# A change to a kernel

A Trainium2 kernel in raw Bass. Each change is traced through the code before it is run; then its result is given, and at the end why.

## The inputs

From the reference program:

~~~python
kernel_name = 'mk_gnn_preln_d4_gnn_r8_69f7ee'
~~~

The reference program's inputs, by name, type and shape:

~~~text
x: float32 [12500, 64]
src: int32 [200000]
dst: int32 [200000]
edge_attr_16: float32 [200000, 16]
edge_type_8: int32 [200000]
edge_weight: float32 [200000]
edge_weight1: float32 [200000, 1]
node_type_4: int32 [12500]
L0_gnn_Wk: float32 [4, 64, 64]
L0_gnn_Wq: float32 [4, 64, 64]
L0_gnn_Wv: float32 [4, 64, 64]
L0_gnn_Wa: float32 [4, 64, 64]
L0_gnn_rel_att: float32 [4, 8, 16, 16]
L0_gnn_rel_msg: float32 [4, 8, 16, 16]
L0_gnn_rel_pri: float32 [4, 8]
L1_gnn_Wa: float32 [64, 64]
L1_gnn_att_w: float32 [128, 1]
L1_gnn_Wg: float32 [64, 64]
L1_gnn_gate_w: float32 [192, 1]
L2_gnn_coeff: float32 [64, 4]
L3_gnn_W1: float32 [144, 64]
L3_gnn_b1: float32 [64]
L3_gnn_W2: float32 [144, 64]
L3_gnn_b2: float32 [64]
L3_gnn_W3: float32 [144, 64]
L3_gnn_b3: float32 [64]
~~~

## The kernel

This version passes the check below. Parts that the changes do not touch are left out, as marked.

~~~python
from contextlib import ExitStack
import numpy as np
import concourse.bass as bass
from concourse import mybir
ALU = mybir.AluOpType
ACT = mybir.ActivationFunctionType
AX = mybir.AxisListType.X
F32 = mybir.dt.float32
BF16 = mybir.dt.bfloat16
F16 = mybir.dt.float16
I32 = mybir.dt.int32
U32 = mybir.dt.uint32
P = 128
N = 12500
E = 200000
D = 64
H = 4
# ... lines 18 to 21 left out
T = -(-N // P)
NP = T * P
REST = N - (P - 1) * T
assert 0 < REST < T
# ... lines 26 to 30 left out
assert NC * C == J
EP = P * J
LAST = E - (P - 1) * J
assert NC % 2 == 0 and 0 < LAST < J and T % 2 == 0
# ... lines 35 to 38 left out
assert T % GRP == 0
GROUPS = T // GRP
LNG = 8
LNGS = -(-T // LNG)
HOT = GROUPS * P // 2
# ... lines 44 to 46 left out
RING = 28
STEP = 4
SHARE = 5
assert STAT <= P and J % STEP == 0 and RING % STEP == 0
EVEN = 112
BIG = 1e30
EPS = 1e-5
ROUND = float(3 * 2 ** 22)
R0 = D + 2 * H
R1 = D + 3 + D
# ... lines 57 to 66 stand in the diff
JP = SEGS * SEG
PART = 1569
PARTS = 8
assert PART * PARTS > P * T and 2 * (SEGS + 1) <= 512
def wait(eng, sem, value):
    if isinstance(value, int) and value <= 0:
        return
    eng.wait_ge(sem, value)
    if not isinstance(value, int) and eng is CARRIER.get("sync"):
        eng.sem_inc(CARRIER["passed"], 1)
# ... lines 77 to 84 left out
def sl(i, scale, offset, size):
    start = i * scale + offset
    return slice(start, start + size) if isinstance(start, int) else bass.ds(start, size)
# ... lines 88 to 91 left out
def alloc(nc, ctx):
    g = Gnn()
    def sb(name, shape, dt=F32):
        return ctx.enter_context(nc.sbuf_tensor(name, shape, dt))
# ... lines 96 to 104 left out
    g.first = sb("first", [P, 1], I32)
# ... lines 106 to 110 left out
    g.ident = sb("ident", [P, P])
# ... lines 112 to 115 left out
    g.Wkv = sb("Wkv", [P, 2, P])
# ... lines 117 to 124 left out
    g.Wt = sb("Wt", [P, 3, D])
# ... lines 126 to 129 left out
    def new_pool_sem(name):
        made.append(ctx.enter_context(nc.semaphore(f"pool{len(made)}_{name}")))
# ... lines 132 to 147 left out
def new_sem(nc, ctx, name):
    handle = ctx.enter_context(nc.semaphore(name))
    LAYER.append(handle)
    return handle
def pool_sem(g, name):
    return g.new_pool_sem(name)
# ... lines 154 to 161 left out
def view(g, at, *shape, dt=F32):
    n = int(np.prod(shape))
    if dt in (BF16, F16):
        ap = g.arena[:, at:at + -(-n // 2)].bitcast(dt)[:, 0:n]
        end = at + -(-n // 2)
    else:
        ap = g.arena[:, at:at + n]
        end = at + n
        if dt != F32:
            ap = ap.bitcast(dt)
    assert end <= ARENA, end
    if len(shape) == 2:
        ap = ap.rearrange("p (a b) -> p a b", b=shape[1])
    if len(shape) == 3:
        ap = ap.rearrange("p (a b c) -> p a b c", b=shape[1], c=shape[2])
    return ap, end
def kept_dst(g):
    return view(g, ARENA - JP, JP, dt=I32)[0]
def rows_of(flat, first, last):
    return flat[first * J:last * J].rearrange("(p j) -> p j", j=J)
NORM_OPS = 8
def norm_buffers(g, at):
    xs, at = view(g, at, GRP, D)
    mean, at = view(g, at, GRP)
    var, at = view(g, at, GRP)
    return (xs, mean, var), at
def norm_cols(nc, dve, g, i, bufs, s_n, s_root):
    v = nc.vector
    xs, mean, var = bufs
    cols, full = sl(i, GRP, 0, GRP), [P, GRP, D]
    done = lambda n: dve.wait_ge(s_n, i * NORM_OPS + n)
    v.tensor_scalar(xs, g.X[:, cols, :], 1.0 / D, None, ALU.mult).then_inc(s_n, 1)
    done(1)
    v.tensor_reduce(mean, xs, AX, ALU.add).then_inc(s_n, 1)
    done(2)
    v.tensor_tensor(g.H[:, cols, :], g.X[:, cols, :], mean.unsqueeze(2).to_broadcast(full), ALU.subtract)\
     .then_inc(s_n, 1)
    done(3)
    v.tensor_tensor(xs, g.H[:, cols, :], g.H[:, cols, :], ALU.mult).then_inc(s_n, 1)
    done(4)
    v.tensor_reduce(var, xs, AX, ALU.add).then_inc(s_n, 1)
    done(5)
# ... lines 204 to 206 left out
    done(7)
# ... lines 208 to 212 left out
def first_phase(nc, ctx, g, a):
    sem = lambda n: new_sem(nc, ctx, "fp_" + n)
    s_pad, s_din, s_xin, s_ein, s_w, s_wlate, s_wconv, s_zero = map(sem, (
# ... lines 216 to 220 left out
    s_n, s_root, s_hm, s_tr, s_ht, s_kv, s_kvc, s_q, s_tab, s_tca, s_qdone = map(sem, (
        "norm", "root", "masked", "turned", "turned_copied", "kv", "kv_copied", "q_copied", "tab", "tab_copied", "q_stored"))
    s_start, s_look, s_d, s_one = map(sem, ("starts", "ends_stored", "d", "types"))
    s_win = pool_sem(g, "windows")
    s_lkd = pool_sem(g, "looked")
    s_scat = pool_sem(g, "scattered")
# ... lines 227 to 229 left out
    assert GROUP % 2 == 0 and 0 < TAIL <= GROUP
# ... lines 231 to 238 left out
    assert AHEAD + FILLED * GROUP == BLANKS and FILLED < MIDDLE + 2
    S1 = SEGS + 1
    at = 0
    q, at = view(g, at, T, D)
    sq = q
    hm, at = view(g, at, GROUP, NT * D)
    ht, kv, tb = ([None] * 2 for _ in range(3))
    for b in range(2):
        ht[b], at = view(g, at, 2 * P)
        kv[b], at = view(g, at, P)
        tb[b], at = view(g, at, ET, 2 * D)
    zeros, at = view(g, at, J)
    prev, at = view(g, at, 1, dt=I32)
    ty, at = view(g, at, T, dt=I32)
    tyf, at = view(g, at, T)
    att, at = view(g, at, ET, D)
    attT, at = view(g, at, ET, D)
    pri, at = view(g, at, ET)
    waT, at = view(g, at, 2 * D)
    vecs, at = view(g, at, 8)
    a2cols, at = view(g, at, P)
    steps_at = at
    steps, at = view(g, at, PART * PARTS, dt=BF16)
    iota_i, at = view(g, at, PART, dt=I32)
    iota_h, at = view(g, at, PART, dt=F16)
# ... lines 264 to 266 left out
    begin_i, at = view(g, at, PARTS, dt=I32)
    begin, at = view(g, at, PARTS)
    heads, at = view(g, at, 1)
    limits, at = view(g, at, PARTS)
    bits, at = view(g, at, SEGS, dt=I32)
    samp, at = view(g, at, 2, S1, dt=BF16)
    delta, at = view(g, at, 2, S1, dt=BF16)
    dm, at = view(g, at, P)
    dm_b, at = view(g, at, P, dt=BF16)
    node_i, at = view(g, at, T1, dt=I32)
    node, at = view(g, at, T1)
    row, at = view(g, at, T1)
    inner_seg, at = view(g, at, T1)
    seg_i, at = view(g, at, T1, dt=I32)
    position, at = view(g, at, T1)
    part_i, at = view(g, at, 1, dt=I32)
    part, at = view(g, at, 1)
    look, at = view(g, at, 1, dt=I32)
    f, at = view(g, at, 8)
    dst_all = kept_dst(g)
    dst = dst_all[:, 0:J]
    assert at <= ARENA - JP, at
    window, over = view(g, steps_at, T1, SEG, dt=I32)
    window_l, over = view(g, over, T1, SEG, dt=BF16)
    assert over <= steps_at + PART * PARTS // 2
    src, idx8 = g.src[:, :], g.spread[:, :].bitcast(I32)
    mean, var, rstd, ends, start, has = (g.small[:, k, :] for k in (0, 1, 2, 3, 6, 7))
# ... lines 294 to 296 left out
    last = slice(P - 1, P)
    with ExitStack() as inner:
        bank = lambda n: inner.enter_context(nc.psum_tensor("fp_" + n, [P, 512], F32))
        ps_t = bank("turn")
        ps_k = [bank(f"kv{b}") for b in range(2)]
        ps_b = [[bank(f"tab{b}{k}") for k in range(2)] for b in range(2)]
        ps_s = bank("samples")
# ... lines 304 to 308 left out
        def _(sp):
            def load(out, in_, signal, slow=False):
                sp.dma_start(out, in_, allow_slow_non_contiguous=slow).then_inc(signal, 16)
            def edges_in(buf, flat, signal):
                load(buf[0:EVEN, :], rows_of(flat, 0, EVEN), signal)
                load(buf[EVEN:P - 1, :], rows_of(flat, EVEN, P - 1), signal)
                load(buf[last, 0:LAST], flat[(P - 1) * J:E].rearrange("(a j) -> a j", a=1), signal)
# ... lines 316 to 318 left out
            for p0, p1 in ((0, EVEN), (EVEN, P - 1)):
                load(g.X[p0:p1, :, :], a["x"][p0 * T:p1 * T, :].rearrange("(p t) f -> p t f", t=T), s_xin)
                load(ty[p0:p1, :], a["node_type_4"][p0 * T:p1 * T].rearrange("(p t) -> p t", t=T), s_xin)
            load(g.X[last, 0:REST, :], a["x"][(P - 1) * T:N, :].rearrange("(a t) f -> a t f", a=1), s_xin)
            load(ty[last, 0:REST], a["node_type_4"][(P - 1) * T:N].rearrange("(a t) -> a t", a=1), s_xin)
# ... lines 324 to 326 left out
            load(prev[1:P, :], a["dst"][0:(P - 1) * J].rearrange("(p j) -> p j", j=J)[:, J - 1:J], s_ein, slow=True)
# ... lines 328 to 337 left out
            for n in range(AHEAD):
                blank(slice(n, n + 1))
# ... lines 340 to 349 left out
            with sp.Fori(1, FILLED) as i:
                body(i, GROUP, filling=True)
            with sp.Fori(FILLED, MIDDLE + 2) as i:
                body(i, GROUP)
            for k in range(3):
                wk = a[f"L3_gnn_W{k + 1}"]
                load(g.Wz[0:D, k, :], wk[0:D, :], s_wconv)
                load(g.Wt[0:D, k, :], wk[D:2 * D, :], s_wconv)
                to = g.Wz if k else g.Wt
                load(to[D:D + ED, k, :], wk[2 * D:2 * D + ED, :], s_wconv)
                load(to[D + ED:K17, k, :], a[f"L3_gnn_b{k + 1}"].rearrange("(a f) -> a f", a=1), s_wconv)
            wait(sp, s_start, 2)
            sp.dma_start(g.end_tab.rearrange("(p t) a -> p (t a)", t=T), g.end_i[:, :]).then_inc(s_look, 16)
            with sp.Fori(MIDDLE + 2, PAIRS - 1) as i:
                body(i, GROUP)
            body(PAIRS - 1, TAIL)
            wait(sp, s_look, 16)
            wait(sp, s_wconv, 16 * 12)
            wait(sp, s_qdone, 16 * PAIRS)
            for b in range(2):
                wait(sp, s_st[b], 16 * (T // 2))
        @block.gpsimd
        def _(pool):
            pool.memset(g.ident[:, :], 0.0).then_inc(s_const, 1)
            pool.iota(iota_i, pattern=[[1, PART]], base=0, channel_multiplier=0).then_inc(s_const, 1)
            pool.iota(begin_i, pattern=[[PART, PARTS]], base=0, channel_multiplier=0).then_inc(s_const, 1)
# ... lines 376 to 378 left out
            pool.affine_select(out=g.ident[:, :], in_=g.ident[:, :], compare_op=ALU.not_equal, fill=1.0,
                               base=0, pattern=[[-1, P]], channel_multiplier=1).then_inc(s_const, 1)
            pool.wait_ge(s_const, 6)
            pool.affine_select(out=dm, in_=g.ident[:, :], compare_op=ALU.not_equal, fill=-1.0,
# ... lines 383 to 391 left out
            for t in range(T):
                if t == GROUP * (MIDDLE + 2):
                    pool.wait_ge(s_look, 16)
                    pool.indirect_dma_start(out=look, out_offset=None, in_=g.end_tab,
                                            in_offset=bass.IndirectOffsetOnAxis(ap=g.first[:, 0:1].bitcast(U32), axis=0))\
# ... lines 397 to 402 left out
        def _(act):
            def load(out, in_, signal=s_w, slow=False):
                act.dma_start(out, in_, allow_slow_non_contiguous=slow).then_inc(signal, 16)
            for k in range(NT):
                r = slice(k % 2 * D, k % 2 * D + D)
                load(g.Wkv[r, k // 2, 0:D], a["L0_gnn_Wk"][k])
                load(g.Wkv[r, k // 2, D:P], a["L0_gnn_Wv"][k])
                load(g.Wq[r, k // 2, :], a["L0_gnn_Wq"][k])
            act.wait_ge(s_pad, 2)
            for h in range(H):
                r = slice(h * HS, h * HS + HS)
                load(att[r, :, h * HS:h * HS + HS], a["L0_gnn_rel_att"][h].rearrange("t d o -> d t o"))
                load(g.Wrel[D + h * HS:D + h * HS + HS, :, D + h * HS:D + h * HS + HS],
                     a["L0_gnn_rel_msg"][h].rearrange("t d o -> d t o"))
                load(pri[r, :], a["L0_gnn_rel_pri"][h:h + 1, :].to_broadcast([HS, ET]))
            for k in range(NT):
                for half in (slice(0, D), slice(D, P)):
                    load(g.Wout[half, k * D:k * D + D], a["L0_gnn_Wa"][k], s_wlate)
            gw = a["L1_gnn_gate_w"]
            for r in (slice(0, D), slice(D, P)):
                load(g.W1[r, 0:D], a["L1_gnn_Wa"], s_wlate)
                load(g.W1[r, D:2 * D], a["L1_gnn_Wg"], s_wlate)
                load(g.W1[r, 2 * D + 1:2 * D + 2], gw[2 * D:3 * D, :], s_wlate)
                load(g.W1[r, 2 * D + 3:2 * D + 4], gw[0:D, :], s_wlate)
            load(vecs[0:D, 0:1], a["L1_gnn_att_w"][0:D, :], s_wlate)
            load(vecs[0:D, 1:2], a["L1_gnn_att_w"][D:2 * D, :], s_wlate)
            load(g.w2row[:, :], gw[D:2 * D, :].rearrange("d one -> one d").to_broadcast([P, D]), s_wlate, slow=True)
# ... lines 430 to 432 left out
            root(0, slice(0, EARLY))
            def copy_turned(i, x):
                act.wait_ge(s_tr, i * GROUP + (x + 1))
                wait(act, s_kv, i * GROUP + (x - 1))
                nc.scalar.copy(ht[x % 2], ps_t[:, 0:2 * P]).then_inc(s_ht, 1)
            def copy_kv(i, x):
# ... lines 439 to 441 left out
                nc.scalar.copy(kv[b], ps_k[b][:, 0:P]).then_inc(s_kvc, 1)
                nc.scalar.copy(q[:, sl(i, GROUP, x, 1), :].rearrange("p a f -> p (a f)"), ps_k[b][:, P:P + D])\
                  .then_inc(s_q, 1)
            def copy_tab(i, x):
# ... lines 446 to 448 left out
                for k in range(2):
                    ins = nc.scalar.copy(tb[b][:, :, k * D:k * D + D], ps_b[b][k][:, :].rearrange("p (e c) -> p e c", c=D))
# ... lines 451 to 461 left out
            root(1, slice(EARLY, T))
# ... lines 463 to 466 left out
        def _(pe):
# ... lines 468 to 472 left out
            for n, ts in enumerate(RUNS):
                wait(pe, s_less, n - 1)
                for slot, t in enumerate(ts):
# ... lines 476 to 480 left out
            for t in range(ET):
                ins = nc.tensor.transpose(ps_att[0:D, t, :], att[0:D, t, :], g.ident[0:D, 0:D])
# ... lines 483 to 487 left out
            def turn(i, x):
# ... lines 489 to 491 left out
                for k in range(2):
                    ins = nc.tensor.transpose(ps_t[:, k * P:k * P + P], hm[:, x, 2 * k * D:2 * k * D + 2 * D],
                                              g.ident[:, :])
                ins.then_inc(s_tr, 1)
            def project(i, x):
# ... lines 497 to 500 left out
                for k in range(2):
                    nc.tensor.matmul(ps_k[b][:, 0:P], g.Wkv[:, k, :], ht[b][:, k * P:k * P + P],
                                     start=(k == 0), stop=(k == 1))
                for k in range(2):
                    ins = nc.tensor.matmul(ps_k[b][:, P:P + D], ht[b][:, k * P:k * P + P], g.Wq[:, k, :],
                                           start=(k == 0), stop=(k == 1))
                ins.then_inc(s_kv, 1)
            def relate(i, x):
# ... lines 509 to 511 left out
                for k in range(2):
                    r = slice(k * D, k * D + D)
# ... lines 514 to 533 left out
            nc.tensor.transpose(ps_w[:, 0:P], g.allT[:, :], g.ident[:, :])
            nc.tensor.transpose(ps_w[0:D, P:P + D], g.W1[0:D, 0:D], g.ident[0:D, 0:D]).then_inc(s_late, 1)
# ... lines 536 to 540 left out
        def _(dve):
# ... lines 542 to 562 left out
            v.tensor_copy(g.first[:, :], dst[:, 0:1])
# ... lines 564 to 584 left out
            for n, ts in enumerate(RUNS):
# ... lines 586 to 638 left out
            early, rest = slice(0, EARLY), slice(EARLY, T)
# ... lines 640 to 682 left out
            v.tensor_scalar(ends, position[:, 1:T1], 1.0 + EP, None, ALU.subtract).then_inc(s_d, 1)
# ... lines 684 to 688 left out
            v.tensor_tensor(ends, ends, has, ALU.mult)
# ... lines 690 to 692 left out
            v.tensor_scalar(g.end_i[:, :], ends, float(EP), None, ALU.add).then_inc(s_start, 1)
# ... lines 694 to 733 left out
def to_psum(nc, act, copies, s_flags):
    for to, of in copies:
        ins = nc.scalar.copy(to, of)
    ins.then_inc(s_flags, 1)
def attention_edges_phase(nc, ctx, g):
    sem = lambda n: new_sem(nc, ctx, "ae_" + n)
# ... lines 740 to 743 left out
    s_gath = [pool_sem(g, f"gathered{b}") for b in range(2)]
    s_first = pool_sem(g, "first")
    s_flags, s_den = sem("flags"), sem("weights")
    at = 0
# ... lines 748 to 750 left out
    qin, at = view(g, at, C, D)
    out, at = view(g, at, C, R0)
    qt, at = view(g, at, D, C1)
    mix, at = view(g, at, D, C1)
    a_, at = view(g, at, C, H)
    args_flat, at = view(g, at, 2 * C1 * H)
    args = args_flat.rearrange("p (a b h) -> p a b h", a=2, h=H)
    wts, at = view(g, at, C, H)
    ends, at = view(g, at, 2, 2 * H)
# ... lines 760 to 762 left out
    with nc.psum_tensor("ae_keep", [P, HF * C1], F32) as keep, nc.psum_tensor("ae_work", [P, HF * C1], F32) as work, \
            nc.psum_tensor("ae_prob", [P, C, H], F32) as prob_t, nc.Block() as block:
# ... lines 765 to 768 left out
        def _(pool):
            pool.indirect_dma_start(out=mix[:, :, :].rearrange("p f j -> p (f j)")[:, 0:D], out_offset=None, in_=g.q_tab,
                                    in_offset=bass.IndirectOffsetOnAxis(ap=g.first[:, 0:1].bitcast(U32), axis=0))\
# ... lines 772 to 785 left out
        def _(act):
            def take(c):
                cols = slice(c * C, c * C + C)
                wait(act, s_prod, 2 * c)
                nc.scalar.copy(keeps[:, :, 1:C1], g.keep[:, cols].unsqueeze(1).to_broadcast([P, HF, C])).then_inc(s_flags, 1)
                act.wait_ge(s_qin, 16 * (c + 1))
                nc.scalar.copy(qt[:, :, 1:C1], qin.rearrange("p j f -> p f j")).then_inc(s_qt, 1)
# ... lines 793 to 798 left out
            for c in range(NC):
# ... lines 800 to 808 left out
                nc.scalar.copy(mix[:, :, 0], mix[:, :, C]).then_inc(s_chained, 1)
                nc.scalar.copy(out[:, :, 0:D].rearrange("p j f -> p f j"), mix[:, :, 1:C1]).then_inc(s_copied, 1)
        @block.vector
        def _(dve):
# ... lines 813 to 815 left out
            v.memset(ends[:, 1, 0:H], 0.0)
            v.memset(ends[:, 1, H:2 * H], -BIG).then_inc(s_init, 1)
# ... lines 818 to 885 left out
def carry_phase(nc, ctx, g, tag, rows, width, last, soft, peak=None):
    sem = lambda n: new_sem(nc, ctx, tag + "_" + n)
    s_v, s_pe, s_a, s_put = map(sem, ("v", "pe", "a", "put"))
    s_row = pool_sem(g, "fixed_rows")
    at = ARENA - 13 * (P + 2)
    bufs = []
    for _ in range(11):
        x, at = view(g, at, P + 1)
        bufs.append(x)
    rep, carry_m, carry_s, decay, own, own_s, back_m, back_s, top, row_rep, peak_carry = bufs
    row, _ = view(g, ARENA - 13 * (P + 2) - 140, width)
    with nc.psum_tensor(tag + "_t", [P, 512], F32) as ps, nc.psum_tensor(tag + "_b", [P, 512], F32) as pb, \
            nc.Block() as block:
        first, count = soft[0:2]
# ... lines 900 to 917 left out
        def _(pe):
# ... lines 919 to 921 left out
            if group2:
                k0, k = group2
                nc.tensor.transpose(ps[0:k, 2 * P:3 * P], last[:, k0:k0 + k], g.ident[:, :]).then_inc(s_pe, 1)
            else:
                nc.tensor.transpose(ps[0:count, 2 * P:3 * P], last[:, 0:count], g.ident[:, :]).then_inc(s_pe, 1)
# ... lines 927 to 986 left out
def attention_end_phase(nc, ctx, g, agg):
    sem = lambda n: new_sem(nc, ctx, "ao_" + n)
    s_v, s_msg, s_tr, s_ht, s_mm, s_x = map(sem, ("v", "messages", "turned", "turned_copied", "multiplied", "x"))
# ... lines 990 to 993 left out
    s_end = [pool_sem(g, f"ends{n}") for n in range(GROUPS)]
    g.s_scattered = pool_sem(g, "scattered")
    W = 132
    HALF = GRP // 2
    at = T * R0
    sel, at = view(g, at, GRP, NT * D)
    ht, rows, msg = ([None] * 2 for _ in range(3))
    for b in range(2):
        ht[b], at = view(g, at, P)
        rows[b], at = view(g, at, GRP, W)
        msg[b], at = view(g, at, GRP, D)
    den, at = view(g, at, GRP, H)
    upd, at = view(g, at, GRP, D)
    dots, at = view(g, at, GRP, D)
    norm, at = norm_buffers(g, at)
# ... lines 1009 to 1016 left out
    with ExitStack() as inner:
        bank = lambda n: inner.enter_context(nc.psum_tensor("ao_" + n, [P, 512], F32))
        ps_t = [bank(f"t{b}") for b in range(2)]
        ps_o = [[bank(f"o{b}{z}") for z in range(2)] for b in range(2)]
# ... lines 1021 to 1023 left out
        def _(pool):
            for i in range(GROUPS):
                for t in range(i * GRP, i * GRP + GRP):
                    at = bass.IndirectOffsetOnAxis(ap=g.end_i[:, t:t + 1].bitcast(U32), axis=0)
                    pool.indirect_dma_start(out=agg[:, t, :], out_offset=None, in_=g.rows0, in_offset=at)\
                        .then_inc(s_end[i], 16)
# ... lines 1030 to 1047 left out
        def _(dve):
            v = nc.vector
            def take(i):
                cols = slice(i * GRP, i * GRP + GRP)
                dve.wait_ge(s_end[i], 16 * GRP)
# ... lines 1053 to 1062 left out
            def give(i):
                cols = slice(i * GRP, i * GRP + GRP)
                for z, ys in enumerate(TWOS):
                    dve.wait_ge(s_mm, i * HALF + ys[-1] + 1)
                    k = len(ys)
                    for b in range(2):
                        tiles = slice(2 * ys[0] + b, 2 * ys[-1] + b + 1, 2)
# ... lines 1070 to 1098 left out
        def _(act):
            def copy_turned(n):
                act.wait_ge(s_tr, n + 1)
                nc.scalar.copy(ht[n % 2], ps_t[n % 2][:, 0:P]).then_inc(s_ht, 1)
# ... lines 1103 to 1130 left out
        def _(pe):
            def turn(n, pair):
                wait(pe, s_ht, n - 1)
                nc.tensor.transpose(ps_t[n % 2][:, 0:P], pair, g.ident[:, :]).then_inc(s_tr, 1)
# ... lines 1135 to 1173 left out
def turn_pairs(pe, act, i, turn, multiply, copy, s_ready, s_tr, s_ht, s_mm, free=False):
    n = GRP // 2
    if act is not None:
        for y in range(n):
# ... lines 1178 to 1180 left out
            copy(y).then_inc(s_ht, 1)
# ... lines 1182 to 1193 left out
def gated_edges_phase(nc, ctx, g):
    sem = lambda n: new_sem(nc, ctx, "ge_" + n)
# ... lines 1196 to 1199 left out
    s_gath = [pool_sem(g, f"gathered{b}") for b in range(2)]
    at = 0
    rin = [None] * 2
    for b in range(2):
        rin[b], at = view(g, at, C, G1)
    out, at = view(g, at, C, R1)
    peak, at = view(g, at, D, C1)
    mix, at = view(g, at, D, C1)
    e, at = view(g, at, C)
    u, at = view(g, at, C)
    args, at = view(g, at, 2, C1)
    wts, at = view(g, at, C)
    ends, at = view(g, at, 2, 3)
    DEN, U, M, GM = D, D + 1, D + 2, D + 3
    s_flags, s_den = sem("flags"), sem("weights")
    s_first, s_sin, s_spread = pool_sem(g, "first"), sem("spread_in"), sem("spread")
    fv, at = view(g, at, 1)
    dest = g.rows1[0:EP, :].rearrange("(p j) f -> p j f", p=P)
    with nc.psum_tensor("ge_pen", [P, HF * C1], F32) as pen_flat, nc.psum_tensor("ge_decay", [P, HF * C1], F32) as decay_flat, \
            nc.psum_tensor("ge_small", [P, 2, C], F32) as few, nc.Block() as block:
# ... lines 1220 to 1238 left out
        def _(act):
            act.wait_ge(s_init, 1)
            for c in range(NC):
# ... lines 1242 to 1244 left out
                nc.scalar.copy(pre, g.pre[:, cols]).then_inc(s_flags, 1)
# ... lines 1246 to 1250 left out
                nc.scalar.copy(peak[:, :, 0], peak[:, :, C])
                nc.scalar.copy(mix[:, :, 0], mix[:, :, C]).then_inc(s_chained, 1)
                nc.scalar.copy(out[:, :, GM:R1].rearrange("p j f -> p f j"), peak[:, :, 1:C1])
                nc.scalar.copy(out[:, :, 0:D].rearrange("p j f -> p f j"), mix[:, :, 1:C1]).then_inc(s_copied, 1)
        @block.vector
        def _(dve):
# ... lines 1257 to 1261 left out
            v.memset(ends[:, 1, 0:2], 0.0)
            v.memset(ends[:, 1, 2:3], -BIG).then_inc(s_init, 1)
# ... lines 1264 to 1270 left out
            for c in range(NC):
                b = c % 2
                r, cols = rin[b], slice(c * C, c * C + C)
                old = ends[:, 1 - b, :]
# ... lines 1275 to 1322 left out
def gated_end_phase(nc, ctx, g, a, agg):
    sem = lambda n: new_sem(nc, ctx, "po_" + n)
    s_v, s_a, s_n, s_root, s_g, s_gsum = map(sem, ("v", "a", "norm", "root", "g", "g_sums"))
    s_pad, s_load, s_tabd, s_sin, s_w, s_prep = map(sem, ("pad", "load", "tabd", "spread_in", "w", "prepared"))
# ... lines 1327 to 1332 left out
    s_end = [pool_sem(g, f"ends{n}") for n in range(GROUPS)]
    s_scat, s_first = pool_sem(g, "scattered"), pool_sem(g, "first")
    full = [P, GRP, D]
    OPS = 10
    at = T * R1
    prod, at = view(g, at, GRP, D)
    rden, at = view(g, at, GRP)
    deg1, at = view(g, at, GRP)
    mean, at = view(g, at, GRP)
    gate, at = view(g, at, GRP)
    norm, at = norm_buffers(g, at)
    early = at
    at = early
    hi, at = view(g, at, J)
    lo, at = view(g, at, J, dt=BF16)
    w6, at = view(g, at, J)
    iota_hi, at = view(g, at, HOT, dt=F16)
    iota_lo, at = view(g, at, LOW, CN, dt=BF16)
    second, at = view(g, at, D)
    mask, at = view(g, at, GRP)
    fv, at = view(g, at, 1)
    one, at = view(g, at, 1)
# ... lines 1355 to 1359 left out
    quot, at = view(g, 0, J)
    near_q, at = view(g, at, J)
    assert at <= early
    ring, at = view(g, 0, RING, HOT, dt=BF16)
# ... lines 1364 to 1368 left out
    second_wide, at = view(g, at, 2 * P, CN, dt=BF16)
    assert at <= early
# ... lines 1371 to 1373 left out
    assert P * CN <= T * D
    at = 0
    u_sb, at = view(g, at, GROUPS, P)
# ... lines 1377 to 1381 left out
    def group(n):
        return slice(n * GRP, n * GRP + GRP)
    def u_of(x):
        return ps_u[0:STAT, x, 0:half].rearrange("k (m s) -> k s m", s=GROUPS)
    with ExitStack() as inner:
        bank = lambda n: inner.enter_context(nc.psum_tensor("po_" + n, [P, 512], F32))
        ps_u = inner.enter_context(nc.psum_tensor("po_u", [P, 2, 512], F32))
        ps_x = [inner.enter_context(nc.psum_tensor(f"po_x{b}", [P, 2, 512], F32)) for b in range(2)]
        half = HOT
        block = inner.enter_context(nc.Block())
        @block.gpsimd
        def _(pool):
            def ends(i):
                for t in range(i * GRP, i * GRP + GRP):
                    at = bass.IndirectOffsetOnAxis(ap=g.end_i[:, t:t + 1].bitcast(U32), axis=0)
                    pool.indirect_dma_start(out=agg[:, t, :], out_offset=None, in_=g.rows1, in_offset=at)\
                        .then_inc(s_end[i], 16)
# ... lines 1399 to 1404 left out
            ends(0)
            for i in range(1, GROUPS):
                ends(i)
# ... lines 1408 to 1412 left out
            pool.indirect_dma_start(out=fv, out_offset=None, in_=g.s_tab,
                                    in_offset=bass.IndirectOffsetOnAxis(ap=g.first[:, 0:1].bitcast(U32), axis=0))\
                .then_inc(s_first, 16)
        @block.sync
        def _(sp):
# ... lines 1418 to 1424 left out
            for i in range(3):
                for k, of in enumerate((0, 2, 3)):
                    p0 = (i * 3 + k) * GRP
                    sp.dma_start(g.spread_poly[p0:p0 + GRP, 0:D], row(of), allow_slow_non_contiguous=True)\
# ... lines 1429 to 1441 left out
        def _(act):
# ... lines 1443 to 1446 left out
            def pieces(c, i):
                b, cols = c % 2, slice(c * CN, c * CN + CN)
                if i == 0:
                    act.wait_ge(s_d, min(c, 1) + 1)
                    wait(act, s_stat, c - 1)
                    for k in range(3):
                        ins = nc.scalar.copy(piece[b][:, k, :], data[k][:, cols])
                else:
                    act.wait_ge(s_left, 2 * c + i)
                    ins = nc.scalar.copy(piece[b][:, 3 * i:3 * i + 3, :], left[i - 1][:, :, :])
# ... lines 1457 to 1461 left out
            def near(m):
# ... lines 1463 to 1465 left out
                nc.scalar.activation(ring[:, n % RING, :], away[m % 2], ACT.Relu, scale=-1.0, bias=one[:, 0:1])\
# ... lines 1467 to 1470 left out
            for m in range(SHARED):
# ... lines 1472 to 1478 left out
                if c + 1 < NCN:
                    for i, at_j in enumerate((18, 23, 29) if c else (29, 34, 39)):
# ... lines 1481 to 1483 left out
            nc.scalar.copy(u_sb[0:STAT, 0:GROUPS:2, 0:P:2], u_of(0)[:, 0:4, :])
            nc.scalar.copy(u_sb[0:STAT, 1:GROUPS:2, 1:P:2], u_of(0)[:, 4:GROUPS, :]).then_inc(s_u, 1)
            def square(n):
                tiles = group(n)
                act.wait_ge(s_sub, n + 1)
                wait(act, s_var, n - 1)
                k = tiles.stop - tiles.start
                nc.scalar.activation(sq[n % 2][:, 0:k, :], g.H[:, tiles, :], ACT.Square).then_inc(s_sq, 1)
# ... lines 1492 to 1494 left out
            def relu(n):
                act.wait_ge(s_rstd, n + 1)
                for t in range(group(n).start, group(n).stop):
                    ins = nc.scalar.activation(g.H[:, t, :], g.H[:, t, :], ACT.Relu, scale=var[:, t:t + 1])
                ins.then_inc(s_h, 1)
            for n in range(GROUPS + 2):
# ... lines 1501 to 1504 left out
                if n >= 2:
                    relu(n - 2)
        @block.tensor
        def _(pe):
            for c in range(NCN):
                pe.wait_ge(s_stat, c + 1)
                for j in range(CN):
# ... lines 1512 to 1516 left out
                    for x in range(2):
                        ins = nc.tensor.matmul(ps_u[:, x, 0:half], wide[c % 2][:, x * P:x * P + P, j], ring[:, n % RING, :],
# ... lines 1519 to 1522 left out
            for n in range(GROUPS):
                wait(pe, s_x, n - 1)
                for x in range(2):
                    ins = nc.tensor.matmul(ps_x[n % 2][:, x, 0:half], u_sb[0:STAT, n, :],
                                           g.spread_poly[0:STAT, x * half:x * half + half], start=True, stop=True)
                ins.then_inc(s_upd, 1)
        @block.vector
        def _(dve):
# ... lines 1531 to 1534 left out
            def body(i):
                cols = slice(i * GRP, i * GRP + GRP)
                done = lambda n: dve.wait_ge(s_v, i * OPS + n)
                dve.wait_ge(s_end[i], 16 * GRP)
# ... lines 1539 to 1542 left out
                done(1)
# ... lines 1544 to 1546 left out
                done(2)
                v.tensor_tensor(mean, agg[:, cols, D + 1], deg1, ALU.mult)
                v.tensor_tensor(gate, gate, g.small[:, 7, cols], ALU.add).then_inc(s_v, 1)
                done(3)
                v.tensor_tensor(gate, gate, mean, ALU.add).then_inc(s_v, 1)
                done(4)
# ... lines 1553 to 1555 left out
                done(6)
                v.reciprocal(gate, gate).then_inc(s_v, 1)
                done(7)
                v.tensor_tensor(gate, gate, rden, ALU.mult).then_inc(s_v, 1)
                done(8)
                v.tensor_tensor(agg[:, cols, 0:D], agg[:, cols, 0:D], gate.unsqueeze(2).to_broadcast(full), ALU.mult)\
                 .then_inc(s_v, 1)
                done(9)
                v.tensor_tensor(g.X[:, cols, :], g.X[:, cols, :], agg[:, cols, 0:D], ALU.add).then_inc(s_v, 1)
                done(10)
# ... lines 1566 to 1588 left out
            v.tensor_reduce(mask[0:STAT, :], g.ident[0:STAT, 0:STAT].rearrange("p (m l) -> p l m", l=GRP), AX, ALU.add)
# ... lines 1590 to 1594 left out
            def lows(c):
                wait(dve, s_stat, c - 1)
                cols = slice(c * CN, c * CN + CN)
                v.tensor_tensor(hot_lo[c % 2], iota_lo, lo[:, cols].unsqueeze(1).to_broadcast([P, LOW, CN]),
                                ALU.is_equal).then_inc(s_hot_lo, 1)
            def leave(c, i):
                b, cols = c % 2, slice(c * CN, c * CN + CN)
# ... lines 1602 to 1618 left out
            def hot(n):
# ... lines 1620 to 1623 left out
                v.tensor_scalar(ring[:, n % RING, :], iota_hi, hi[:, n:n + 1], None, ALU.is_equal).then_inc(s_hot, 1)
# ... lines 1625 to 1635 left out
            for cols in (slice(0, CN), slice(CN, J)):
# ... lines 1637 to 1663 left out
            def centre(n):
                tiles = group(n)
                k = tiles.stop - tiles.start
                x = g.X[:, tiles, :]
                dve.wait_ge(s_upd, n + 1)
                v.tensor_tensor(x.rearrange("p (h t) f -> p h (t f)", h=2), x.rearrange("p (h t) f -> p h (t f)", h=2),
                                ps_x[n % 2][:, :, 0:half], ALU.add).then_inc(s_x, 1)
                dve.wait_ge(s_x, n + 1)
                v.tensor_reduce(mu[:, tiles], x, AX, ALU.add).then_inc(s_mean, 1)
                dve.wait_ge(s_mean, 2 * n + 1)
                v.tensor_scalar(mu[:, tiles], mu[:, tiles], 1.0 / D, None, ALU.mult).then_inc(s_mean, 1)
                dve.wait_ge(s_mean, 2 * n + 2)
                v.tensor_tensor(g.H[:, tiles, :], x, mu[:, tiles].unsqueeze(2).to_broadcast([P, k, D]), ALU.subtract)\
                 .then_inc(s_sub, 1)
            def spread_of(n):
                tiles = group(n)
                k = tiles.stop - tiles.start
                dve.wait_ge(s_sq, n + 1)
                v.tensor_reduce(var[:, tiles], sq[n % 2][:, 0:k, :], AX, ALU.add).then_inc(s_g, 1)
                dve.wait_ge(s_g, n + 1)
                v.tensor_scalar(var[:, tiles], var[:, tiles], 1.0 / D, EPS, ALU.mult, ALU.add).then_inc(s_var, 1)
            def inverse(n):
                dve.wait_ge(s_sd, n + 1)
                v.reciprocal(var[:, group(n)], var[:, group(n)]).then_inc(s_rstd, 1)
            for n in range(GROUPS + 2):
                if n < GROUPS:
                    centre(n)
                if 1 <= n <= GROUPS:
# ... lines 1692 to 1701 stand in the diff
    s_in, s_copied, s_st, s_chained = map(sem, ("taken", "copied", "stored", "chained"))
    s_scaled, s_tr, s_ht, s_mm, s_z = map(sem, ("scaled", "turned", "turned_copied", "multiplied", "z"))
    s_last, s_chain, s_back, s_put, s_degs, s_zx = map(sem, ("last_turned", "chain", "carry_back", "put", "degs", "zx"))
    s_ctr, s_cht, s_cmm, s_sum, s_relu, s_out = map(sem, (
        "rows_turned", "rows_copied", "rows_multiplied", "summed", "relu", "out"))
# ... lines 1707 to 1719 stand in the diff
    for b in range(2):
# ... lines 1721 to 1729 stand in the diff
    last = rows[:, C - 1, :]
    dest = table_rows[0:EP, :].rearrange("(p j) f -> p j f", p=P)
    flat = a["edge_attr_16"]
    attrs = flat[0:(P - 1) * J, :].rearrange("(p j) f -> p j f", j=J)
    last_attrs = flat[(P - 1) * J:E, :].rearrange("(p j) f -> p j f", j=LAST)
    with ExitStack() as inner:
# ... lines 1736 to 1743 stand in the diff
            gather_columns(pool, g.tab3, g.src, rin, s_gath, s_in)
            fix = bass.IndirectOffsetOnAxis(ap=g.fix[:, 0:1].bitcast(U32), axis=0)
            pool.wait_ge(s_st, 16 * NC)
            pool.indirect_dma_start(out=row, out_offset=None, in_=table_rows, in_offset=fix).then_inc(s_row, 16)
            pool.wait_ge(s_put, 1)
# ... lines 1749 to 1756 stand in the diff
        @block.sync
        def _(sp):
            def load_attrs(c):
                b = c % 2
                cols = slice(c * C, c * C + C)
                sp.dma_start(ea[b][0:EVEN, :, :], attrs[0:EVEN, cols, :]).then_inc(s_ea[b], 16)
                sp.dma_start(ea[b][EVEN:P - 1, :, :], attrs[EVEN:P - 1, cols, :]).then_inc(s_ea[b], 16)
# ... lines 1764 to 1769 stand in the diff
                    load_attrs(c)
            for c in range(NC):
                wait(sp, s_in, c + 1)
                if k == 0 and c + 2 < NC:
                    load_attrs(c + 2)
# ... lines 1775 to 1783 stand in the diff
                      .then_inc(s_out, 16)
                    n_out += 1
                else:
                    wait(sp, s_sum, done)
                    for p0, p1 in ((0, EVEN), (EVEN, P - 1)):
                        sp.dma_start(out_rows[p0 * T:p1 * T, :].rearrange("(p t) f -> p t f", t=T)[:, t0:t1, :],
                                     g.X[p0:p1, t0:t1, :]).then_inc(s_out, 16)
                        n_out += 1
                    if t0 < REST:
                        whole = min(t1, REST)
                        sp.dma_start(out_rows[(P - 1) * T + t0:(P - 1) * T + whole, :].rearrange("(a t) f -> a t f", a=1),
                                     g.X[P - 1:P, t0:whole, :]).then_inc(s_out, 16)
# ... lines 1796 to 1798 left out
        def _(act):
            def take(c):
                b, cols = c % 2, slice(c * C, c * C + C)
                act.wait_ge(s_init, 2)
                wait(act, s_rows, c)
                nc.scalar.copy(keeps[:, :, 1:C1], g.keep[:, cols].unsqueeze(1).to_broadcast([P, HF, C])).then_inc(s_flags, 1)
                if c:
                    nc.scalar.copy(chain[:, :, 0], chain[:, :, C]).then_inc(s_chained, 1)
                    act.wait_ge(s_chained, c)
                act.wait_ge(s_gath[b], (c // 2 + 1) * 16 * C)
                if k == 0:
                    act.wait_ge(s_ea[b], 16 * sum(2 + (LAST > x * C) for x in range(b, c + 1, 2)))
                    nc.scalar.copy(chain[:, D:R3, 1:C1], ea[b].rearrange("p j f -> p f j"))
                nc.scalar.copy(chain[:, 0:D, 1:C1], rin[b].rearrange("p j f -> p f j")).then_inc(s_in, 1)
            def give(c):
                act.wait_ge(s_rows, c + 1)
                wait(act, s_st, 16 * c)
                nc.scalar.copy(rows.rearrange("p j f -> p f j"), chain[:, :, 1:C1]).then_inc(s_copied, 1)
            def scale(t):
                b = t % 2
                wait(act, s_tr, t - 1)
                ins = nc.scalar.activation(hd[b][:, 0:D], g.H[:, t, :], ACT.Copy, scale=g.deg[:, t:t + 1])
                if k:
                    ins = nc.scalar.copy(hd[b][:, D:K17], g.E17[:, t, :])
                ins.then_inc(s_scaled, 1)
            def copy_turned(t):
# ... lines 1825 to 1827 left out
                nc.scalar.copy(ht[b][0:K_Z, 0:P], ps_t[b][0:K_Z, 0:P]).then_inc(s_ht, 1)
            def copy_z(t):
                b = t % 2
                act.wait_ge(s_mm, t + 1)
                nc.scalar.copy(z[:, t, :], ps_o[b][:, 0:D]).then_inc(s_z, 1)
            scale(0)
            for c in range(NC):
                take(c)
                for t in range(c * BATCH, min(c * BATCH + BATCH, T)):
                    if t + 1 < T:
                        scale(t + 1)
                    copy_turned(t)
                    if t:
                        copy_z(t - 1)
                if c * BATCH < T <= c * BATCH + BATCH:
# ... lines 1843 to 1861 stand in the diff
                b = t % 2
                pe.wait_ge(s_scaled, t + 1)
                wait(pe, s_ht, t - 1)
                nc.tensor.transpose(ps_t[b][0:K_Z, 0:P], hd[b][:, 0:K_Z], g.ident[:, :]).then_inc(s_tr, 1)
            turn(0)
            for t in range(T):
# ... lines 1868 to 1872 left out
                nc.tensor.matmul(ps_o[b][:, 0:D], ht[b][0:K_Z, 0:P], g.Wz[0:K_Z, k, :], start=True, stop=True)\
# ... lines 1874 to 1876 left out
            nc.tensor.transpose(ps_t[0][0:width, 0:P], last, g.ident[:, :]).then_inc(s_last, 1)
            pe.wait_ge(s_chain, 2)
            nc.tensor.transpose(ps_t[1][:, 0:width], carry[0:width, 0:P], g.ident[0:width, 0:width]).then_inc(s_back, 1)
            pe.wait_ge(s_z, T)
            pe.wait_ge(s_put, 1)
# ... lines 1882 to 1906 stand in the diff
            v.memset(chain[:, :, 0], 0.0).then_inc(s_init, 1)
            v.memset(keeps[:, :, 0], 0.0).then_inc(s_init, 1)
            flat = chain.rearrange("p f j -> p (f j)")
            for c in range(NC):
                dve.wait_ge(s_flags, c + 1)
# ... lines 1912 to 1919 left out
            v.tensor_tensor_scan(out=carry[0:width, 1:P + 1], data0=g.allT[0:width, :], data1=ps_t[0][0:width, 0:P],
                                 initial=0.0, op0=ALU.mult, op1=ALU.add).then_inc(s_chain, 1)
            if k == 0:
                dve.wait_ge(s_st, 16 * NC)
                v.tensor_copy(cat[:, :, K17 - 1], g.deg[:, :]).then_inc(s_degs, 1)
            dve.wait_ge(s_back, 1)
            dve.wait_ge(s_row, 16)
            v.tensor_tensor(row, row, ps_t[1][:, 0:width], ALU.add).then_inc(s_put, 1)
            dve.wait_ge(s_z, T)
# ... lines 1929 to 1941 stand in the diff
    with ExitStack() as whole:
        g = alloc(nc, whole)
        CARRIER["sync"] = nc.sync
        CARRIER["passed"] = whole.enter_context(nc.semaphore("sync_passed"))
        with ExitStack() as ctx:
# ... lines 1947 to 1970 left out
    to, _ = view(g, ARENA - 13 * (P + 2) - 140 - 140, width)
# ... lines 1972 to 1995 left out
~~~

## The check

Each version is built for the chip and then run in the instruction-level simulator with its race detector on. The run must end, and the outputs must be finite and agree with the reference within bounds. A version can fail by a data race, a semaphore race, a deadlock, NaN or inf, wrong values, a read of memory that it has not written, or a refusal by the build. The simulator fills memory that was never written with NaN and refuses most reads of bytes that still belong to an earlier tile. The race detector takes semaphore waits and drains, with what follows from them, as order. Queue order serves between TensorE's matmuls and transposes, except in the row-tile case below; on another engine it does not order a compute instruction's write after an earlier compute instruction's read, whatever the distance. It also counts as data races, when nothing orders them, two engines on one PSUM bank and 32-partition quadrant, reads included; two matmuls from different row tiles of one tiling mode into one bank and quadrant; and two Pool instructions in which different Q7 cores both read or both write the same 16 partitions, the cores being counted from each operand's start partition. A wait on an engine's compute instruction covers its earlier compute instructions. Most reads of SBUF or PSUM bytes last written under another tensor's name are refused, padding included.

## Change 1, to the kernel above

~~~diff
--- before.py
+++ after.py
@@ -57,10 +57,8 @@
 R3 = D + ED
 G1 = 2 * D + 2
 K17 = D + ED + 1
-QUAD = 4
-QUADS = -(-T // QUAD)
 BATCH = 3
-BATCHES = -(-QUADS // BATCH)
+UNIT = 8
 ARENA = 25600
 SEG = 32
 SEGS = -(-J // SEG)
@@ -1692,10 +1690,14 @@
                     spread_of(n - 1)
                 if n >= 2:
                     inverse(n - 2)
-def quad_tiles(q):
-    return range(q * QUAD, min((q + 1) * QUAD, T))
-def batch_tiles(n):
-    return n * BATCH * QUAD, min((n + 1) * BATCH * QUAD, T)
+def units_of(sizes):
+    first = 0
+    units = []
+    for n in sizes:
+        units.append(range(first, first + n))
+        first += n
+    assert first == T
+    return units
 def conv_layer(nc, ctx, g, a, k, out_rows):
     sem = lambda n: new_sem(nc, ctx, f"cv{k}_" + n)
     s_init, s_flags, s_rows = map(sem, ("init", "flags", "rows"))
@@ -1707,13 +1709,17 @@
     s_ea = [sem(f"attrs{b}") for b in range(2)]
     s_gath = [pool_sem(g, f"gathered{b}") for b in range(2)]
     s_row = pool_sem(g, "fixed_rows")
-    s_end = [pool_sem(g, f"ends{n}") for n in range(BATCHES)]
+    s_blank, s_pair = sem("pair_blank"), sem("pair_in")
+    paired = k > 0
+    units = units_of([UNIT] * 11 + [4, 4, 2])
+    ring = 3 if paired else 2
+    s_end = [pool_sem(g, f"ends{n}") for n in range(len(units))]
     width = R3 if k == 0 else D
     table_rows = g.rows3 if k == 0 else g.rows3b
     K_Z = D if k == 0 else K17
     K_T = K17 if k == 0 else D
     at = 0
-    rin, ea, hd, ht = ([None] * 2 for _ in range(4))
+    rin, ea, hd = ([None] * 2 for _ in range(3))
     for b in range(2):
         rin[b], at = view(g, at, C, D)
     rows, at = view(g, at, C, width)
@@ -1721,9 +1727,12 @@
         ea[b], at = view(g, at, C, ED)
     chain, at = view(g, at, width, C1)
     z, at = view(g, at, T, D)
+    turned = UNIT * P // (2 if paired else 1)
     for b in range(2):
         hd[b], at = view(g, at, K17)
-        ht[b], at = view(g, at, QUAD * P)
+    ht = [None] * ring
+    for b in range(ring):
+        ht[b], at = view(g, at, turned)
     carry, at = view(g, at, P + 1)
     row, at = view(g, at, width)
     cat, at = view(g, at, T, K_T)
@@ -1736,8 +1745,8 @@
         bank = lambda n, w=512: inner.enter_context(nc.psum_tensor(f"cv{k}_{n}", [P, w], F32))
         keep = bank("keep", HF * C1)
         keeps = keep[:, :].rearrange("p (f j) -> p f j", j=C1)
-        ps_t = [bank(f"t{b}") for b in range(2)]
-        ps_o = [bank(f"o{b}") for b in range(2)]
+        ps_t = [bank(f"t{b}", turned) for b in range(ring)]
+        ps_o = [bank(f"o{b}") for b in range(ring)]
         block = inner.enter_context(nc.Block())
         @block.gpsimd
         def _(pool):
@@ -1749,8 +1758,8 @@
             pool.indirect_dma_start(out=table_rows, out_offset=fix, in_=row, in_offset=None).then_inc(s_row, 16)
             pool.wait_ge(s_row, 32)
             pool.wait_ge(s_last, 1)
-            for n in range(BATCHES):
-                for t in range(*batch_tiles(n)):
+            for n, tiles in enumerate(units):
+                for t in tiles:
                     ends = bass.IndirectOffsetOnAxis(ap=g.end_i[:, t:t + 1].bitcast(U32), axis=0)
                     pool.indirect_dma_start(out=cat[:, t, 0:width], out_offset=None, in_=table_rows, in_offset=ends)\
                         .then_inc(s_end[n], 16)
@@ -1764,6 +1773,10 @@
                 n = min(LAST - c * C, C)
                 if n > 0:
                     sp.dma_start(ea[b][P - 1:P, 0:n, :], last_attrs[:, c * C:c * C + n, :]).then_inc(s_ea[b], 16)
+            if paired:
+                wait(sp, s_blank, 1)
+                for half in (slice(0, D), slice(D, P)):
+                    sp.dma_start(g.Wkv[half, k - 1, half], a[f"L3_gnn_W{k + 1}"][D:2 * D, :]).then_inc(s_pair, 16)
             wait(sp, s_init, 1)
             if k == 0:
                 for c in range(2):
@@ -1775,9 +1788,9 @@
                 wait(sp, s_copied, c + 1)
                 sp.dma_start(dest[:, c * C:c * C + C, :], rows).then_inc(s_st, 16)
             n_out = 0
-            for n in range(BATCHES):
-                t0, t1 = batch_tiles(n)
-                done = min((n + 1) * BATCH, QUADS)
+            for n, tiles in enumerate(units):
+                t0, t1 = tiles.start, tiles.stop
+                done = n + 1
                 if k < 2:
                     wait(sp, s_relu, done)
                     sp.dma_start(g.tab3.rearrange("(p t) f -> p t f", t=T)[:, t0:t1, :], g.H[:, t0:t1, :])\
@@ -1843,19 +1856,20 @@
                     copy_z(T - 1)
                 give(c)
             def relu(q):
-                tiles = quad_tiles(q)
+                tiles = units[q]
                 act.wait_ge(s_sum, q + 1)
                 h = g.H[:, tiles[0]:tiles[-1] + 1, :].rearrange("p t f -> p (t f)")
                 nc.scalar.activation(h, h, ACT.Relu).then_inc(s_relu, 1)
-            for q in range(QUADS):
-                n = len(quad_tiles(q)) * P
+            depth = P if paired else K_T
+            for q, tiles in enumerate(units):
+                n = len(tiles) * P // (2 if paired else 1)
                 act.wait_ge(s_ctr, q + 1)
-                wait(act, s_cmm, q - 1)
-                nc.scalar.copy(ht[q % 2][0:K_T, 0:n], ps_t[q % 2][0:K_T, 0:n]).then_inc(s_cht, 1)
+                wait(act, s_cmm, q - ring + 1)
+                nc.scalar.copy(ht[q % ring][0:depth, 0:n], ps_t[q % ring][0:depth, 0:n]).then_inc(s_cht, 1)
                 if q and k < 2:
                     relu(q - 1)
             if k < 2:
-                relu(QUADS - 1)
+                relu(len(units) - 1)
         @block.tensor
         def _(pe):
             def turn(t):
@@ -1882,25 +1896,42 @@
             if k == 0:
                 pe.wait_ge(s_degs, 1)
             def turn_rows(q):
-                tiles = quad_tiles(q)
-                pe.wait_ge(s_end[q // BATCH], 16 * (batch_tiles(q // BATCH)[1] - batch_tiles(q // BATCH)[0]))
-                wait(pe, s_cht, q - 1)
-                for x, t in enumerate(tiles):
-                    ins = nc.tensor.transpose(ps_t[q % 2][0:K_T, x * P:x * P + P], cat[:, t, :], g.ident[:, :])
+                tiles = units[q]
+                pe.wait_ge(s_end[q], 16 * len(tiles))
+                wait(pe, s_cht, q - ring + 1)
+                if paired:
+                    for x, t in enumerate(tiles[::2]):
+                        ins = nc.tensor.transpose(ps_t[q % ring][:, x * P:x * P + P], cat[:, t:t + 2, :].rearrange("p a f -> p (a f)"),
+                                                  g.ident[:, :])
+                else:
+                    for x, t in enumerate(tiles):
+                        ins = nc.tensor.transpose(ps_t[q % ring][0:K_T, x * P:x * P + P], cat[:, t, :], g.ident[:, :])
                 ins.then_inc(s_ctr, 1)
-            turn_rows(0)
-            for q in range(QUADS):
-                if q + 1 < QUADS:
-                    turn_rows(q + 1)
+            def multiply_rows(q):
                 pe.wait_ge(s_cht, q + 1)
-                wait(pe, s_sum, q - 1)
-                for x, t in enumerate(quad_tiles(q)):
-                    ins = nc.tensor.matmul(ps_o[q % 2][:, x * D:x * D + D], ht[q % 2][0:K_T, x * P:x * P + P],
-                                           g.Wt[0:K_T, k, :], start=True, stop=True)
+                wait(pe, s_sum, q - ring + 1)
+                if paired:
+                    for x in range(len(units[q]) // 2):
+                        ins = nc.tensor.matmul(ps_o[q % ring][:, x * P:x * P + P], ht[q % ring][:, x * P:x * P + P],
+                                               g.Wkv[:, k - 1, :], start=True, stop=True)
+                else:
+                    for x in range(len(units[q])):
+                        ins = nc.tensor.matmul(ps_o[q % ring][:, x * D:x * D + D], ht[q % ring][0:K_T, x * P:x * P + P],
+                                               g.Wt[0:K_T, k, :], start=True, stop=True)
                 ins.then_inc(s_cmm, 1)
+            if paired:
+                pe.wait_ge(s_pair, 16 * 2)
+            for q in range(ring - 1):
+                turn_rows(q)
+            for q in range(len(units)):
+                if q + ring - 1 < len(units):
+                    turn_rows(q + ring - 1)
+                multiply_rows(q)
         @block.vector
         def _(dve):
             v = nc.vector
+            if paired:
+                v.memset(g.Wkv[:, k - 1, :], 0.0).then_inc(s_blank, 1)
             for b in range(2):
                 v.memset(ea[b], 0.0)
             v.memset(carry[:, 0:1], 0.0).then_inc(s_chain, 1)
@@ -1929,13 +1960,13 @@
             if k == 2:
                 v.tensor_tensor(z, z, g.X[:, :, :], ALU.add).then_inc(s_zx, 1)
                 dve.wait_ge(s_zx, 1)
-            for q in range(QUADS):
-                tiles = quad_tiles(q)
-                cols = slice(tiles[0], tiles[-1] + 1)
+            for q, tiles in enumerate(units):
+                cols = slice(tiles.start, tiles.stop)
                 dve.wait_ge(s_cmm, q + 1)
                 ins = v.tensor_tensor((g.H if k < 2 else g.X)[:, cols, :].rearrange("p t f -> p (t f)"),
                                       z[:, cols, :].rearrange("p t f -> p (t f)"),
-                                      ps_o[q % 2][:, 0:len(tiles) * D], ALU.add).then_inc(s_sum, 1)
+                                      ps_o[q % ring][:, 0:len(tiles) * D], ALU.add)
+                ins.then_inc(s_sum, 1)
                 if k == 0:
                     v.tensor_copy(g.E17[:, cols, 0:ED], cat[:, cols, D:D + ED])
 def graph_layers(nc, a, out):
~~~

### Trace

1. Hunks in order.
- Constants: `QUAD`, `QUADS`, `BATCHES` go; `UNIT = 8` comes; `BATCH = 3` stays for the edge loop.
- `units_of` replaces `quad_tiles` and `batch_tiles`, with `assert first == T`.
- New semaphores `s_blank`, `s_pair`; `paired = k > 0`; 14 units; `ring` 3 or 2; `s_end` has one pool semaphore per unit.
- `ht` becomes a ring of `turned` words each in the arena.
- PSUM: `ps_t` takes width `turned`; `ps_t` and `ps_o` have `ring` entries.
- Pool: gathers into `cat` counted per unit on `s_end[n]`.
- SP: two loads into diagonal blocks of `g.Wkv[:, k - 1, :]`; output stores per unit.
- ACT: copy `ps_t` to `ht` by `q % ring`, wait on `s_cmm`.
- PE: `turn_rows`, `multiply_rows`, wait on `s_pair`.
- DVE: memset of `g.Wkv[:, k - 1, :]`; sum from `ps_o[q % ring]`.

2. Units. T = ceil(12500/128) = 98; 88 + 4 + 4 + 2 = 98, so the assert holds. Every unit starts at an even tile and has an even length, so `tiles[::2]` pairs whole. REST = 12500 − 127·98 = 54. Unit 6 is 48..56: `whole = min(56, 54) = 54`; unit 7 starts at 56, past REST, and skips the last partition. `n_out` counts what is issued.

3. PSUM space. J and C are left out. LAST = E − 127·J must lie in (0, J), so J is 1563..1574; `J % STEP == 0` leaves 1564, 1568, 1572. The edge loop runs 3 tiles per chunk, so NC ≥ 33, even, dividing J: 1564 = 34·46 gives C = 46, C1 = 47; 1568 = 56·28 is also possible. HF is left out. The first phase's neighbours bound it: `ae_keep` and `ae_work`, each HF·C1 wide, sit beside `ae_prob` in 8 banks, so `keep` takes at most 3 banks and a fraction. Does the new set fit? For k = 0, `turned` = 1024: two `ps_t` of 2 banks, two `ps_o` of 1, total 6, plus `keep`. For k > 0, `turned` = 512: 3 + 3 = 6, plus `keep`. The fit needs `keep` ≤ 2 banks, HF·C1 ≤ 1024 words. With C1 = 47, HF = 16 gives 752 words, 2 banks, total 8; HF = 32 gives 1504 words, 3 banks, total 9. A hint: `chain` has `width` 80 for k = 0 (ED = 16 from `edge_attr_16`) and 64 otherwise; HF = 16 divides both, 32 does not divide 80. `gated_edges_phase` with three tensors fits under either. The deciding line is left out; the divisor argument favours 16.

4. Bank crossing for k = 0. Transposes write `ps_t[..][0:K_T, x*P:x*P+P]`, x = 0..7, columns up to 1024; each 128-column output lies inside one bank (x 0..3 first bank, 4..7 second). The ACT copy reads 1024 fp32 columns across two banks; the Trainium skill, "Advanced Engine Details and Errata", states trn2 reads several PSUM banks in one instruction. Matmul outputs: x·64 up to 512, one bank. Paired: x = 0..3, x·128 up to 512. DVE reads `len(tiles) * D` ≤ 512. All in range.

5. Arena. Words for k = 0, C = 46, K17 = 81: rin 5888, rows 3680, ea 1472, chain 3760, z 6272, hd 162, ht 2048, carry 129, row 80, cat 98·81 = 7938. The sum is 31429, above ARENA = 25600; with the old ht of 1024 it is 30405, also above, which disagrees with the passing code. With C = 28, C1 = 29: rin 3584, rows 2240, ea 896, chain 2320, giving 9040; plus z 6272, hd 162, carry 129, row 80, cat 7938 makes 23621; the old ht gives 24645, which fits. So C = 28, J = 1568, NC = 56 agrees with the passing code (LAST = 200000 − 199136 = 864). J = 1572 = 4·3·131 offers even NC ≥ 33 only with C ≤ 6 (NC = 262, C = 6), or C ≤ 3; other J = 1564 splits are NC = 68, C = 23 and NC = 92, C = 17. SEG = 32 with SEGS = 49 gives JP = 1568 for both 1564 and 1568.

6. The new total for C = 28: 23621 + 2·1024 = 25669 words = 102676 bytes against 25600 words = 102400 bytes. `view` holds `assert end <= ARENA, end`; the last printed view, `cat`, would end at 25669, over by 69 words, 276 bytes. The diff prints every view from `at = 0` to `cat`, and `last = rows[...]` follows directly. Recount: rin 2·28·64 = 3584; rows 28·80 = 2240, at 5824; ea 2·28·16 = 896, at 6720; chain 80·29 = 2320, at 9040; z, at 15312; hd 162, at 15474; ht 2048, at 17522; carry, at 17651; row, at 17731; cat 7938, at 25669. For C = 23 (C1 = 24): rin 2944, rows 1840, ea 736, chain 1920, sum 7440, total 24069, which fits. The general total is 16709 + 320·C: it fits for C ≤ 27 and fails at 28; the old total 15685 + 320·C allows C ≤ 30.

7. Which C? `NC * C == J` with the definitions left out. Step 3's guess of HF is redone: with C1 = 29, HF = 32 gives 928 words, 2 banks, total 8 banks; with C1 = 24, HF up to 42 fits. `gated_end_phase` uses CN near 40+ (`at_j` up to 39): 1564 = 34·46 or 1568 = 28·56, 32·49. `P * CN <= T * D` gives CN ≤ 49, so 46 or 49, undecided. Attention arena for C = 28: left-out buffers, not formable. J = ceil(200000/128) = 1563 rounds to 1564 under STEP 4, with C = 23 and NC = 68; 1568 comes from C = 28 or 32-rounding. A separate `JP = SEGS * SEG` and `dst = dst_all[:, 0:J]` suggest J < JP, which favours 1564 and a fit at C = 23 or 17. The overflow is therefore possible, not shown.

8. `g.Wkv` reuse. First-phase PE reads end in an earlier Block. The memset increments `s_blank`; SP waits 1, then two DMAs of [64, 64] into `[0:64, k-1, 0:64]` and `[64:128, k-1, 64:128]` raise `s_pair` to 32; PE waits 32 before any multiply. Slots 0 and 1 serve k = 1, 2. Ordered throughout, under the same tensor name.

9. Values. The transposed pair puts tile t features on partitions 0..63, tile t+1 on 64..127; times the block-diagonal W[D:2D] gives columns 0..63 for t, 64..127 for t+1, matching `(t f)` in the DVE sum. The old path read `g.Wt[0:64, k]` = `wk[D:2D]`, the same rows.

10. Ring waits, ring 3. `turn_rows(q)` waits `s_cht ≥ q − 2`: q = 3 reuses slot 0 after copy 0; q = 13 needs 11, copy 10, slot 1. ACT copy q waits `s_cmm ≥ q − 2`; multiply q waits `s_sum ≥ q − 2`. PE order turn 0, 1, 2, multiply 0, turn 3: copy 0 needs only `s_ctr ≥ 1`; relu(q−1) needs multiply q−1, issued after turn q+1, which needs copy q−2, already done. No cycle. Ring 2 reproduces the old waits. Earlier users of slots 0 and 1 are closed by `s_z ≥ T` and `s_put ≥ 1`; slot 2 is fresh. Stores wait `s_relu` or `s_sum ≥ n + 1`, one per unit.

11. Semaphores: `s_end` grows from 9 to 14 per layer; part of the pool allocator is left out.

12. Weighing. No printed line shows a certain fault. Open risks are all build refusals: arena overflow if C = 28, PSUM if `keep` exceeds 2 banks, semaphore count. The riskiest new access is the matmul read of `g.Wkv[:, k - 1, :]`, closed by `pe.wait_ge(s_pair, 16 * 2)`. The forecast is a pass, with refusal the next likeliest.

Verdict before the run: it passes the check (chance of passing: 66 in 100).

### Result

The version passed the check. It also gave the right result on a Trainium2 chip.

## Why change 1 passed

A near version failed with a data race:

~~~text
PsumBankConflict: PSUM bank conflict (core 0): PE WRITE(cv1_o0) and the earlier PE WRITE(cv1_o0) both use PSUM bank 5, partitions 0-31, and nothing orders them: the earlier instruction is PE instruction #5056 and engine PE is only synchronized with PE instructions through #5047. PSUM collision: two Tensor Engine matmuls from different row tiles (stationary operands at SBUF partitions 0 and 64, tiling mode 64x128) write the same PSUM bank quadrant (partitions 0-127 and 0-127) without ordering. The PE array runs different row tiles of one tiling mode concurrently; on trn2 this is NRT error 1004 (PSUM_COLLISION) at 4 or more fp32 columns per matmul and silently wrong sums at 1-2 columns.
[cut]
~~~

From that version to this one (the hunks that bear on the fault; 4 others are left out):

~~~diff
--- before.py
+++ after.py
@@ -1908,12 +1911,15 @@
                 pe.wait_ge(s_cht, q + 1)
                 wait(pe, s_sum, q - ring + 1)
-                for x, t in enumerate(units[q]):
-                    if paired:
-                        r = slice(x % 2 * D, x % 2 * D + D)
-                        of, weights = ht[q % ring][r, x // 2 * P:x // 2 * P + P], g.Wt[r, k, :]
-                    else:
-                        of, weights = ht[q % ring][0:K_T, x * P:x * P + P], g.Wt[0:K_T, k, :]
-                    ins = nc.tensor.matmul(ps_o[q % ring][:, x * D:x * D + D], of, weights, start=True, stop=True)
+                if paired:
+                    for x in range(len(units[q]) // 2):
+                        ins = nc.tensor.matmul(ps_o[q % ring][:, x * P:x * P + P], ht[q % ring][:, x * P:x * P + P],
+                                               g.Wkv[:, k - 1, :], start=True, stop=True)
+                else:
+                    for x in range(len(units[q])):
+                        ins = nc.tensor.matmul(ps_o[q % ring][:, x * D:x * D + D], ht[q % ring][0:K_T, x * P:x * P + P],
+                                               g.Wt[0:K_T, k, :], start=True, stop=True)
                 ins.then_inc(s_cmm, 1)
+            if paired:
+                pe.wait_ge(s_pair, 16 * 2)
             for q in range(ring - 1):
                 turn_rows(q)
@@ -1925,4 +1931,6 @@
         def _(dve):
             v = nc.vector
+            if paired:
+                v.memset(g.Wkv[:, k - 1, :], 0.0).then_inc(s_blank, 1)
             for b in range(2):
                 v.memset(ea[b], 0.0)
~~~

The place most open to failure is the paired matmul loop in `multiply_rows`. Each transposed pair puts tile t on partitions 0..63 of `ht` and tile t+1 on 64..127, and all products of a unit land in one bank of `ps_o`.

The near version multiplied the halves separately: `r = slice(x % 2 * D, x % 2 * D + D)` gave stationary operands at partitions 0 and 64 in turn, each writing `ps_o[q % ring][:, x * D:x * D + D]`. The message names this case: two row tiles of mode 64x128 writing `cv1_o0`, bank 5, unordered; #5056 is the earlier of the two, and the start partitions 0 and 64 make them one even x and one odd x. The rule comes from the message and from the Trainium skill, "PSUM — Partial Sum Buffer": different row tiles of one tiling mode may not write one bank and quadrant at once, whatever the columns, and the collision was measured on trn2.

This version multiplies `ht[q % ring][:, x * P:x * P + P]`, all 128 partitions, against the block-diagonal `g.Wkv[:, k - 1, :]`. There is one row tile, so queue order serves; the unpaired `0:K_T` operands all start at partition 0. The new weights are ordered memset, `s_blank`, two loads, then `pe.wait_ge(s_pair, 16 * 2)`.

The trace in hindsight. The forecast was right. Steps 8 to 10 decided it: weights ordered, values matching, ring waits sound. No step asked whether row tiles share a bank, the risk that the near version shows.

Step 3's "at most 3 banks and a fraction" is a loose upper bound, and step 5's list of J = 1564 splits omits NC = 46, C = 34, which step 6's bound of C ≤ 30 excludes. Steps 3, 5, 6, 7 and 11 rested on left-out lines. The pass settles them: C ≤ 27, `keep` ≤ 2 banks, enough semaphores.

To carry over. When a change packs two 64-feature tiles into one 128-partition transpose, check the start partition and depth of each following matmul's operands. Halves at partitions 0 and 64 are different row tiles and, in one tiling mode, must not write one PSUM bank and quadrant unordered; one 128-deep matmul against block-diagonal weights stays in a single row tile.
